# A change to a kernel

A Trainium2 kernel in raw Bass. Each change is traced through the code before it is run; then its result is given, and at the end why.

## The inputs

From the reference program:

~~~python
kernel_name = 'mk_flamingo_gated_d1_seqx_r8_361fb1'
~~~

The reference program's inputs, by name, type and shape:

~~~text
x: float32 [8, 128, 512]
ctx_4096: float32 [8, 128, 512]
mask_BxSxS2_bk0: bool [8, 128, 128]
g_xattn: float32 [1]
g_ffn: float32 [1]
L0_xattn_position_bias: float32 [32, 128, 128]
L0_xattn_ln_weight: float32 [512]
L0_xattn_w_q: float32 [4096, 512]
L0_xattn_w_k: float32 [4096, 512]
L0_xattn_w_v: float32 [4096, 512]
L0_xattn_w_out: float32 [512, 4096]
L0_ffn_W_base: float32 [512, 512]
L0_ffn_b_base: float32 [512]
L0_ffn_W_router: float32 [8, 512]
L0_ffn_A: float32 [8, 16, 512]
L0_ffn_B: float32 [8, 512, 16]
~~~

## The kernel

This version passes the check below. Parts that the changes do not touch are left out, as marked.

~~~python
from contextlib import ExitStack
import concourse.bass as bass
from concourse import mybir
F32 = mybir.dt.float32
F32R = mybir.dt.float32r
U8 = mybir.dt.uint8
U32 = mybir.dt.uint32
ALU = mybir.AluOpType
ACT = mybir.ActivationFunctionType
AX = mybir.AxisListType
P = 128
B = 8
D = 512
DC = D // P
H = 32
HALF = B // 2
W = HALF * P
PAIRS = H // 2
STEPS = 4 * PAIRS
E = 8
R = 16
ER = E * R
EPS = 1e-5
SCALING = 32 / R
MASKED = 1e30
def flamingo_block(nc, x, ctx_t, mask, gates, bias, ln_w, w_qk, w_v, w_o, w_base, w_lora, w_up, b_base, out):
    stack = ExitStack()
    with stack:
        def sb(name, shape, dt=F32):
            return stack.enter_context(nc.sbuf_tensor(name, shape, dt))
        def sem(name):
            return stack.enter_context(nc.semaphore(name))
        acc = sb("acc", [P, B, D])
        res = sb("res", [P, B, D])
# ... lines 35 to 42 left out
        raw_qk = sb("raw_qk", [P, 2, 2 * D])
        raw_v = sb("raw_v", [P, 2 * D])
        raw_o = sb("raw_o", [P, 2 * D])
# ... lines 46 to 55 left out
        sc = sb("sc", [P, W])
        pr = sb("pr", [P, W])
# ... lines 58 to 60 left out
        bm = sb("bm", [P, HALF, P])
        mask8 = sb("mask8", [P, B, P], U8)
        mneg = sb("mneg", [P, B, P])
        allowed = sb("allowed", [P, B])
        ident = sb("ident", [P, P])
        lnw = sb("lnw", [P, DC])
        gate = sb("gate", [P, 2])
        tg = sb("tg", [P, 2])
        half_pow = sb("half_pow", [P, HALF])
        stats = sb("stats", [P, B, 6])
        mv = sb("mv", [P, B, 2])
        var_e = sb("var_e", [P, B])
        rstd = sb("rstd", [P, B])
        rms = sb("rms", [P, B])
        nmax = sb("nmax", [P, HALF])
        sums = sb("sums", [P, HALF])
        rinv = sb("rinv", [P, HALF])
# ... lines 78 to 88 left out
        bb = sb("bb", [P, D])
        ps_q, ps_k, ps_s, ps_t, ps_v, ps_a, ps_o0, ps_o1 = [
            stack.enter_context(nc.psum_tensor(f"ps_{n}", [P, W], F32))
            for n in ("q", "k", "s", "t", "v", "a", "o0", "o1")]
        ps_o = [ps_o0, ps_o1]
        ps_x = [[ps_s, ps_t, ps_o0, ps_o1],
                [ps_a, ps_t, ps_o0, ps_o1]]
        ps_x1 = [ps_t, ps_q, ps_s, ps_v, ps_t, ps_o1, ps_t, ps_o1]
        ps_lora = [ps_k, ps_q]
        ps_base = [ps_s, ps_v, ps_a, ps_o0]
        x_in = [sem("x_in0"), sem("x_in1")]
        ctx_in = [sem("ctx_in0"), sem("ctx_in1")]
        mask_in, small_in, bb_in = sem("mask_in"), sem("small_in"), sem("bb_in")
        wqk_in = [sem("wqk_in0"), sem("wqk_in1")]
        wv_in, wo_in, bias_in = sem("wv_in"), sem("wo_in"), sem("bias_in")
        res_in, ffn_in = sem("res_in"), sem("ffn_in")
        stored = sem("stored")
        ident_zero, ident_ok, consts_ok, pool_chain = sem("ident_zero"), sem("ident_ok"), sem("consts_ok"), sem("pool_chain")
        mneg_ok, allowed_ok, tanh_ok = sem("mneg_ok"), sem("allowed_ok"), sem("tanh_ok")
        bn_ok, mv_ok, scales_ok, xr_ok = sem("bn_ok"), sem("mv_ok"), sem("scales_ok"), sem("xr_ok")
        xr_used, xt_hi_ok, xt_lo_ok = sem("xr_used"), sem("xt_hi_ok"), sem("xt_lo_ok")
        ct_hi_ok, ct_lo_ok = sem("ct_hi_ok"), sem("ct_lo_ok")
        wqk_hi_ok = [sem("wqk_hi_ok0"), sem("wqk_hi_ok1")]
        wqk_lo_ok = [sem("wqk_lo_ok0"), sem("wqk_lo_ok1")]
        wv_hi_ok, wv_lo_ok, wo_hi_ok, wo_lo_ok = sem("wv_hi_ok"), sem("wv_lo_ok"), sem("wo_hi_ok"), sem("wo_lo_ok")
# ... lines 114 to 116 left out
        at_hi_ok, at_lo_ok = sem("at_hi_ok"), sem("at_lo_ok")
        bm_ok, biased, nmax_ok, exp_ok, inv_ok, pr_ok, acc_ok = [
            sem(n) for n in ("bm_ok", "biased", "nmax_ok", "exp_ok", "inv_ok", "pr_ok", "acc_ok")]
        x1_ok, bn1_ok, mv1_ok, rstd1_ok, x1n_ok = [sem(n) for n in ("x1_ok", "bn1_ok", "mv1_ok", "rstd1_ok", "x1n_ok")]
        x1t_ps, x1t_hi_ok, x1t_lo_ok = sem("x1t_ps"), sem("x1t_hi_ok"), sem("x1t_lo_ok")
        bg_ok, x1b_ok = sem("bg_ok"), sem("x1b_ok")
        ffn_hi_ok, ffn_lo_ok = sem("ffn_hi_ok"), sem("ffn_lo_ok")
        lora_ps, base_ps, route, lexp_ok, hw_ok = [sem(n) for n in ("lora_ps", "base_ps", "route", "lexp_ok", "hw_ok")]
        hwt_ps, hwt_hi_ok, hwt_lo_ok, y_ps, y_ok = [sem(n) for n in ("hwt_ps", "hwt_hi_ok", "hwt_lo_ok", "y_ps", "y_ok")]
        ctx_raw = res[:, :, :].rearrange("p b d -> p (b d)").rearrange("p (h c n) -> p h c n", h=2, c=DC)
        xr_buf = [sc, pr]
        base_hi = wqk_hi[:, :, :].rearrange("p h n -> p (h n)").rearrange("p (c n) -> p c n", c=DC)
        base_lo = wqk_lo[:, :, :].rearrange("p h n -> p (h n)").rearrange("p (c n) -> p c n", c=DC)
        LW = ER + E
        lora_hi = wv_hi[:, :, :].rearrange("p c n -> p (c n)")[:, 0:DC * LW].rearrange("p (c n) -> p c n", c=DC)
        lora_lo = wv_lo[:, :, :].rearrange("p c n -> p (c n)")[:, 0:DC * LW].rearrange("p (c n) -> p c n", c=DC)
        up_hi, up_lo = q_hi, q_lo
        hw = bm[:, :, :]
        ROUTE_SHIFTED = 4
        ROUTE_STEPS = 24
        def wqk(w, hp, which, c):
            at = (which * DC + c) * P
            return w[:, hp, at:at + P]
        def three_passes(pe, dst, pairs, first=True, last=True):
# ... lines 141 to 146 left out
        def batches(i):
            return (2 * i, 2 * i + 1)
        block = stack.enter_context(nc.Block())
        @block.sync
        def _(sp):
            sp.dma_start(acc[:, 0:HALF, :], x[:, 0:HALF, :]).then_inc(x_in[0], 16)
            sp.dma_start(raw_v[:, :], w_v[0, :, :]).then_inc(wv_in, 16)
            sp.dma_start(raw_qk[:, 0, :], w_qk[0, :, :]).then_inc(wqk_in[0], 16)
            sp.dma_start(acc[:, HALF:B, :], x[:, HALF:B, :]).then_inc(x_in[1], 16)
            sp.dma_start(raw_qk[:, 1, :], w_qk[1, :, :]).then_inc(wqk_in[1], 16)
            sp.dma_start(bias_sb[:, :, :], bias[0, :, :, :]).then_inc(bias_in, 16)
            sp.dma_start(raw_o[:, :], w_o[0, :, :]).then_inc(wo_in, 16)
            sp.dma_start(bb[:, :], b_base).then_inc(bb_in, 16)
            with sp.Fori(0, PAIRS - 1) as i:
                sp.wait_ge(wv_lo_ok, i + 1)
                sp.dma_start(raw_v[:, :], w_v[i + 1, :, :]).then_inc(wv_in, 16)
                for hp in range(2):
                    sp.wait_ge(wqk_lo_ok[hp], i + 1)
                    sp.dma_start(raw_qk[:, hp, :], w_qk[2 * i + (2 + hp), :, :]).then_inc(wqk_in[hp], 16)
                sp.wait_ge(wo_lo_ok, i + 1)
                sp.dma_start(raw_o[:, :], w_o[i + 1, :, :]).then_inc(wo_in, 16)
                sp.wait_ge(bm_ok, 4 * i + 4)
                sp.dma_start(bias_sb[:, :, :], bias[i + 1, :, :, :]).then_inc(bias_in, 16)
            sp.wait_ge(ct_lo_ok, 2)
            sp.dma_start(res[:, :, :], x).then_inc(res_in, 16)
            sp.wait_ge(wqk_lo_ok[0], PAIRS)
            sp.wait_ge(wqk_lo_ok[1], PAIRS)
            sp.dma_start(raw_qk[:, :, :].rearrange("p h n -> p (h n)"), w_base).then_inc(ffn_in, 16)
            sp.wait_ge(wv_lo_ok, PAIRS)
            sp.dma_start(raw_v[:, 0:DC * LW], w_lora).then_inc(ffn_in, 16)
            sp.wait_ge(wo_lo_ok, PAIRS)
            sp.dma_start(raw_o[:, 0:D], w_up).then_inc(ffn_in, 16)
            for t in range(B):
                sp.wait_ge(y_ok, t + 1)
                sp.dma_start(out[:, t, :], acc[:, t, :]).then_inc(stored, 16)
            sp.wait_ge(stored, 16 * B)
        @block.gpsimd
        def _(pool):
            pool.memset(ident[:, :], 0.0).then_inc(ident_zero, 1)
            pool.wait_ge(ident_zero, 1)
            pool.affine_select(out=ident[:, :], in_=ident[:, :], compare_op=ALU.not_equal, fill=1.0,
                               base=0, pattern=[[-1, P]], channel_multiplier=1).then_inc(ident_ok, 1)
            for e in range(E):
                pool.memset(expert[:, e:e + 1], float(e)).then_inc(consts_ok, 1)
            pool.memset(half_pow[:, :], -0.5).then_inc(consts_ok, 1)
            pool.wait_ge(consts_ok, E + 1)
            steps = [0]
            def link(op):
                op.then_inc(pool_chain, 1)
                steps[0] += 1
                pool.wait_ge(pool_chain, steps[0])
            def rsqrt(dst, src):
                link(pool.tensor_scalar(src, src, EPS, 0.0, ALU.add, ALU.add))
                return pool.tensor_tensor(dst, src, half_pow[:, :], ALU.pow)
            for h in range(2):
                own = slice(HALF * h, HALF * h + HALF)
                pool.wait_ge(mv_ok, HALF * h + HALF)
                link(pool.tensor_copy(var_e[:, own], mv[:, own, 1]))
                link(rsqrt(rstd[:, own], var_e[:, own]))
                link(pool.tensor_tensor(rms[:, own], rstd[:, own], rstd[:, own], ALU.mult))
                link(pool.tensor_tensor(rms[:, own], rms[:, own], mv[:, own, 1], ALU.mult))
                link(pool.tensor_scalar(rms[:, own], rms[:, own], EPS, 0.0, ALU.add, ALU.add))
                pool.tensor_tensor(rms[:, own], rms[:, own], half_pow[:, :], ALU.pow).then_inc(scales_ok, 1)
                if h == 0:
                    pool.wait_ge(mask_in, 16)
                    pool.tensor_scalar(mneg[:, :, :], mask8[:, :, :], -1.0, MASKED, ALU.add, ALU.mult).then_inc(mneg_ok, 1)
                    pool.wait_ge(mneg_ok, 1)
            def mask_step(s, j, g):
                if j == 0:
                    pool.wait_ge(bias_in, 16 * g + 16)
                own = slice(HALF * (j // 2), HALF * (j // 2) + HALF)
                head_bias = bias_sb[:, j % 2:j % 2 + 1, :].to_broadcast([P, HALF, P])
                pool.tensor_tensor(bm[:, :, :], head_bias, mneg[:, own, :], ALU.add).then_inc(bm_ok, 1)
            mask_step(0, 0, 0)
            pool.wait_ge(biased, 1)
            mask_step(1, 1, 0)
            with pool.Fori(0, PAIRS - 1) as i:
                for n, (j, g) in enumerate(((2, i), (3, i), (0, i + 1), (1, i + 1))):
                    s = 4 * i + (2 + n)
                    pool.wait_ge(biased, s)
                    mask_step(s, j, g)
            for s in range(STEPS - 2, STEPS):
                pool.wait_ge(biased, s)
                mask_step(s, s % 4, PAIRS - 1)
            for h in range(2):
                own = slice(HALF * h, HALF * h + HALF)
                pool.wait_ge(mv1_ok, HALF * h + HALF)
                link(pool.tensor_copy(var_e[:, own], mv[:, own, 1]))
                rsqrt(rstd[:, own], var_e[:, own]).then_inc(rstd1_ok, 1)
                if h == 0:
                    pool.wait_ge(bg_ok, 1)
                pool.wait_ge(x1n_ok, HALF * h + HALF)
                for t in range(HALF * h, HALF * h + HALF):
                    pool.tensor_tensor(res[:, t, :], res[:, t, :], bb[:, :], ALU.add).then_inc(x1b_ok, 1)
        @block.scalar
        def _(act):
            act.dma_start(ctx_raw[:, 0, :, :], ctx_t[0, :, :, :]).then_inc(ctx_in[0], 16)
            act.dma_start(lnw[:, :], ln_w).then_inc(small_in, 16)
            act.dma_start(gate[:, :], gates).then_inc(small_in, 16)
            act.dma_start(ctx_raw[:, 1, :, :], ctx_t[1, :, :, :]).then_inc(ctx_in[1], 16)
            act.dma_start(mask8[:, :, :], mask).then_inc(mask_in, 16)
            def ctx_part(h):
                act.wait_ge(ctx_in[h], 16)
                act.activation(ct_hi[:, :, W * h:W * h + W], ctx_raw[:, h, :, :], ACT.Copy).then_inc(ct_hi_ok, 1)
            def split_wqk(hp, g):
                act.wait_ge(wqk_in[hp], 16 * g + 16)
                act.activation(wqk_hi[:, hp, :], raw_qk[:, hp, :], ACT.Copy).then_inc(wqk_hi_ok[hp], 1)
            def split_wv(g):
                act.wait_ge(wv_in, 16 * g + 16)
                act.activation(wv_hi[:, :, :], raw_v[:, :], ACT.Copy).then_inc(wv_hi_ok, 1)
# ... lines 257 to 259 left out
            def split_q(s):
                act.wait_ge(q_ps, s + 1)
                act.activation(q_hi[:, :], ps_q[:, :], ACT.Copy).then_inc(q_hi_ok, 1)
            def split_k(s):
                act.wait_ge(k_ps, s + 1)
                act.activation(k_hi[:, :], ps_k[:, :], ACT.Copy).then_inc(k_hi_ok, 1)
            def split_v(u, i):
                act.wait_ge(v_ps, u + 1)
                act.activation(v_hi[:, 2 * i:2 * i + 2, :], ps_v[:, :], ACT.Copy).then_inc(v_hi_ok, 1)
            def scale_tokens(h):
                act.wait_ge(scales_ok, h + 1)
                for t in range(HALF * h, HALF * h + HALF):
                    act.wait_ge(acc_ok, t + 1)
                    if t >= 2:
                        act.wait_ge(xr_used, t - 1)
                    act.activation(xr_buf[t % 2][:, :], acc[:, t, :], ACT.Copy, scale=rms[:, t:t + 1]).then_inc(xr_ok, 1)
            def token_hi(h):
                act.wait_ge(xr_used, HALF * h + HALF)
                for c in range(DC):
                    act.activation(xt_hi[:, c, W * h:W * h + W], ps_x[h][c][:, :], ACT.Copy,
                                   scale=lnw[:, c:c + 1]).then_inc(xt_hi_ok, 1)
            ctx_part(0)
            split_wv(0)
            split_wqk(0, 0)
            split_v(0, 0)
            split_v(1, 1)
            split_k(0)
            act.wait_ge(small_in, 32)
            scale_tokens(0)
            token_hi(0)
            split_q(0)
            act.activation(tg[:, :], gate[:, :], ACT.Tanh).then_inc(tanh_ok, 1)
            ctx_part(1)
            split_wqk(1, 0)
            scale_tokens(1)
            token_hi(1)
            def slot(s, j, g, qk=True, v=True):
                if j == 2 and v:
                    act.wait_ge(v_ps, s + 2)
                    split_wv(g + 1)
                act.wait_ge(nmax_ok, s + 1)
                for k in range(HALF):
                    own = slice(P * k, P * k + P)
                    last = act.activation(pr[:, own], sc[:, own], ACT.Exp, bias=nmax[:, k:k + 1], accum_out=sums[:, k:k + 1])
                last.then_inc(exp_ok, 1)
                if qk:
                    split_q(s + 1)
                if j == 2:
                    split_wo(g)
                if qk:
                    split_k(s + 1)
                act.wait_ge(t_ps, s + 1)
                act.activation(pt_hi[:, :], ps_t[:, :], ACT.Copy).then_inc(pt_hi_ok, 1)
                if j >= 2 and v:
                    split_wqk(j - 2, g + 1)
                if v:
                    split_v(s + 2, (j + 2) % 4)
                act.wait_ge(a_ps, s + 1)
                act.activation(at_hi[:, j, :], ps_a[:, :], ACT.Copy).then_inc(at_hi_ok, 1)
# ... lines 319 to 322 left out
                slot(4 * i + 3, 3, i)
                slot(4 * i + 4, 0, i + 1)
                slot(4 * i + 5, 1, i + 1)
            slot(STEPS - 2, 2, PAIRS - 1, v=False)
            act.wait_ge(ffn_in, 48)
            act.activation(lora_hi, raw_v[:, 0:DC * LW], ACT.Copy).then_inc(ffn_hi_ok, 1)
            slot(STEPS - 1, 3, PAIRS - 1, qk=False, v=False)
            act.activation(base_hi, raw_qk[:, :, :].rearrange("p h n -> p (h n)"), ACT.Copy).then_inc(ffn_hi_ok, 1)
            act.activation(up_hi[:, :], raw_o[:, 0:D], ACT.Copy).then_inc(ffn_hi_ok, 1)
            def x1_hi(h):
                for t in range(HALF * h, HALF * h + HALF):
# ... lines 334 to 348 left out
        def _(ve):
            def lo(dst, src, hi):
                return ve.tensor_tensor(dst, src, hi.bitcast(F32), ALU.subtract)
            def moments(h, src, bn_sem, mv_sem, before=None):
                for t in range(HALF * h, HALF * h + HALF):
                    if before:
                        before(t)
                    ve.bn_stats(stats[:, t, :], src[:, t, :]).then_inc(bn_sem, 1)
                    ve.wait_ge(bn_sem, t + 1)
                    ve.bn_aggr(mv[:, t, :], stats[:, t, :]).then_inc(mv_sem, 1)
            def center(h):
                ve.wait_ge(mv_ok, HALF * h + HALF)
                ve.wait_ge(scales_ok, h + 1)
                for t in range(HALF * h, HALF * h + HALF):
                    ve.tensor_scalar(acc[:, t, :], acc[:, t, :], mv[:, t, 0:1], rstd[:, t:t + 1],
                                     ALU.subtract, ALU.mult).then_inc(acc_ok, 1)
            def ctx_part(h):
                ve.wait_ge(ct_hi_ok, h + 1)
                lo(ct_lo[:, :, W * h:W * h + W], ctx_raw[:, h, :, :], ct_hi[:, :, W * h:W * h + W]).then_inc(ct_lo_ok, 1)
            def split_wqk(hp, g):
                ve.wait_ge(wqk_hi_ok[hp], g + 1)
                lo(wqk_lo[:, hp, :], raw_qk[:, hp, :], wqk_hi[:, hp, :]).then_inc(wqk_lo_ok[hp], 1)
            def split_wv(g):
                ve.wait_ge(wv_hi_ok, g + 1)
                lo(wv_lo[:, :, :], raw_v[:, :].rearrange("p (c n) -> p c n", c=DC), wv_hi[:, :, :]).then_inc(wv_lo_ok, 1)
# ... lines 374 to 376 left out
            def split_q(s):
                ve.wait_ge(q_hi_ok, s + 1)
                lo(q_lo[:, :], ps_q[:, :], q_hi[:, :]).then_inc(q_lo_ok, 1)
            def split_k(s):
                ve.wait_ge(k_hi_ok, s + 1)
                lo(k_lo[:, :], ps_k[:, :], k_hi[:, :]).then_inc(k_lo_ok, 1)
            def split_v(u, i):
                ve.wait_ge(v_hi_ok, u + 1)
                own = slice(2 * i, 2 * i + 2)
                lo(v_lo[:, own, :], ps_v[:, :].rearrange("p (b n) -> p b n", b=2), v_hi[:, own, :]).then_inc(v_lo_ok, 1)
            def token_lo(h):
                for c in range(DC):
                    ve.wait_ge(xt_hi_ok, DC * h + c + 1)
                    own = slice(W * h, W * h + W)
                    ve.scalar_tensor_tensor(xt_lo[:, c, own], ps_x[h][c][:, :], lnw[:, c:c + 1],
                                            xt_hi[:, c, own].bitcast(F32), ALU.mult, ALU.subtract).then_inc(xt_lo_ok, 1)
            def accumulate(w, i):
                for n, t in enumerate(batches(i)):
                    ve.wait_ge(o_ps, 2 * w + (n + 1))
                    ve.tensor_tensor(acc[:, t, :], ps_o[n][:, :], acc[:, t, :], ALU.add).then_inc(acc_ok, 1)
            ve.wait_ge(x_in[0], 16)
            moments(0, acc, bn_ok, mv_ok)
            ctx_part(0)
            split_wv(0)
            center(0)
            split_wqk(0, 0)
            split_v(0, 0)
            split_v(1, 1)
            split_k(0)
            ve.wait_ge(small_in, 32)
            token_lo(0)
            split_q(0)
            ve.wait_ge(x_in[1], 16)
            moments(1, acc, bn_ok, mv_ok)
            ctx_part(1)
            split_wqk(1, 0)
            center(1)
            ve.wait_ge(mask_in, 16)
            ve.tensor_reduce(allowed[:, :], mask8[:, :, :], AX.X, ALU.max).then_inc(allowed_ok, 1)
            ve.wait_ge(allowed_ok, 1)
            token_lo(1)
            def slot(s, j, g, qk=True, v=True, o=True):
                ve.wait_ge(s_ps, s + 1)
                ve.wait_ge(bm_ok, s + 1)
                ve.tensor_tensor(sc[:, :], ps_s[:, :], bm[:, :, :].rearrange("p b k -> p (b k)"), ALU.add).then_inc(biased, 1)
                ve.wait_ge(biased, s + 1)
                ve.tensor_reduce(nmax[:, :], sc[:, :].rearrange("p (b k) -> p b k", b=HALF), AX.X, ALU.max,
                                 negate=True).then_inc(nmax_ok, 1)
                if j == 2 and v:
                    split_wv(g + 1)
                ve.wait_ge(exp_ok, s + 1)
                ve.reciprocal(rinv[:, :], sums[:, :]).then_inc(inv_ok, 1)
                ve.wait_ge(inv_ok, s + 1)
                for k in range(HALF):
                    own = slice(P * k, P * k + P)
                    t = HALF * (j // 2) + k
                    last = ve.tensor_scalar(pr[:, own], pr[:, own], rinv[:, k:k + 1], allowed[:, t:t + 1],
                                            ALU.mult, ALU.mult)
                last.then_inc(pr_ok, 1)
                if qk:
                    split_q(s + 1)
                if j == 2:
                    split_wo(g)
                if qk:
                    split_k(s + 1)
                ve.wait_ge(pt_hi_ok, s + 1)
                lo(pt_lo[:, :], ps_t[:, :], pt_hi[:, :]).then_inc(pt_lo_ok, 1)
                if j >= 2 and v:
                    split_wqk(j - 2, g + 1)
                if v:
                    split_v(s + 2, (j + 2) % 4)
                ve.wait_ge(at_hi_ok, s + 1)
                lo(at_lo[:, j, :], ps_a[:, :], at_hi[:, j, :]).then_inc(at_lo_ok, 1)
                if o:
                    accumulate(s - 2, (j + 2) % 4)
            slot(0, 0, 0, o=False)
            slot(1, 1, 0, o=False)
            with ve.Fori(0, PAIRS - 1) as i:
                slot(4 * i + 2, 2, i)
                slot(4 * i + 3, 3, i)
                slot(4 * i + 4, 0, i + 1)
                slot(4 * i + 5, 1, i + 1)
            slot(STEPS - 2, 2, PAIRS - 1, v=False)
            ve.wait_ge(ffn_hi_ok, 1)
            lo(lora_lo, raw_v[:, 0:DC * LW].rearrange("p (c n) -> p c n", c=DC), lora_hi).then_inc(ffn_lo_ok, 1)
            slot(STEPS - 1, 3, PAIRS - 1, qk=False, v=False)
            def residual(h):
                def add(t):
                    ve.scalar_tensor_tensor(res[:, t, :], acc[:, t, :], tg[:, 0:1], res[:, t, :],
                                            ALU.mult, ALU.add).then_inc(x1_ok, 1)
                    ve.wait_ge(x1_ok, t + 1)
                moments(h, res, bn1_ok, mv1_ok, add)
            def center1(h):
                ve.wait_ge(rstd1_ok, h + 1)
                for t in range(HALF * h, HALF * h + HALF):
                    ve.tensor_scalar(acc[:, t, :], res[:, t, :], mv[:, t, 0:1], rstd[:, t:t + 1],
                                     ALU.subtract, ALU.mult).then_inc(x1n_ok, 1)
            def x1_lo(h):
                for t in range(HALF * h, HALF * h + HALF):
                    ve.wait_ge(x1t_hi_ok, t + 1)
                    own = slice(P * t, P * t + P)
                    lo(xt_lo[:, :, own], ps_x1[t][:, :].rearrange("p (c n) -> p c n", c=DC),
                       xt_hi[:, :, own]).then_inc(x1t_lo_ok, 1)
            steps = [0]
            def link(op, wait=True):
                op.then_inc(route, 1)
                steps[0] += 1
                if wait:
                    ve.wait_ge(route, steps[0])
# ... lines 486 to 524 left out
            def finish(h):
                for t in range(HALF * h, HALF * h + HALF):
                    ve.wait_ge(y_ps, t + 1)
                    ve.wait_ge(x1b_ok, t + 1)
                    ve.scalar_tensor_tensor(acc[:, t, :], ps_base[t % 4][:, :], tg[:, 1:2], res[:, t, :],
                                            ALU.mult, ALU.add).then_inc(y_ok, 1)
            ve.wait_ge(tanh_ok, 1)
            ve.wait_ge(res_in, 16)
            residual(0)
            accumulate(STEPS - 2, 2)
            ve.wait_ge(bb_in, 16)
            ve.tensor_scalar(bb[:, :], bb[:, :], tg[:, 1:2], None, ALU.mult).then_inc(bg_ok, 1)
            center1(0)
            accumulate(STEPS - 1, 3)
            ve.wait_ge(ffn_hi_ok, 3)
            lo(base_lo, raw_qk[:, :, :].rearrange("p h n -> p (h n)").rearrange("p (c n) -> p c n", c=DC), base_hi).then_inc(ffn_lo_ok, 1)
            lo(up_lo[:, :], raw_o[:, 0:D], up_hi[:, :]).then_inc(ffn_lo_ok, 1)
            x1_lo(0)
            residual(1)
            routing(0)
            center1(1)
            x1_lo(1)
# ... lines 547 to 552 left out
        def _(pe):
# ... lines 554 to 561 left out
            def values(i):
                for n, t in enumerate(batches(i)):
                    own = slice(P * t, P * t + P)
                    last = three_passes(pe, ps_v[:, 2 * P * n:2 * P * n + 2 * P],
                                        [((ct_hi[:, c, own], ct_lo[:, c, own]), (wv_hi[:, c, :], wv_lo[:, c, :]))
                                         for c in range(DC)])
                last.then_inc(v_ps, 1)
            def output(i):
                for n, t in enumerate(batches(i)):
                    own = slice(P * (t % HALF), P * (t % HALF) + P)
                    first = 2 * (t // HALF)
                    three_passes(pe, ps_o[n][:, :],
                                 [((at_hi[:, first + hp, own], at_lo[:, first + hp, own]),
                                   (wo_hi[:, hp, :], wo_lo[:, hp, :])) for hp in range(2)]).then_inc(o_ps, 1)
            def first_transposes(h):
                for t in range(HALF * h, HALF * h + HALF):
                    pe.wait_ge(xr_ok, t + 1)
                    for c in range(DC):
                        last = pe.transpose(ps_x[h][c][:, P * (t % HALF):P * (t % HALF) + P],
                                            xr_buf[t % 2][:, P * c:P * c + P], ident[:, :])
                    last.then_inc(xr_used, 1)
            pe.wait_ge(ct_lo_ok, 1)
            pe.wait_ge(wv_lo_ok, 1)
            values(0)
            pe.wait_ge(v_lo_ok, 1)
            values(1)
            pe.wait_ge(wqk_lo_ok[0], 1)
            keys(0)
            pe.wait_ge(ident_ok, 1)
            first_transposes(0)
            pe.wait_ge(xt_lo_ok, DC)
            queries(0)
            first_transposes(1)
            def slot(s, j, g, qk=True, v=True, o=True, start=False):
                nxt, ahead = (j + 1) % 4, (j + 2) % 4
                pe.wait_ge(q_lo_ok, s + 1)
                pe.wait_ge(k_lo_ok, s + 1)
# ... lines 599 to 620 left out
                if v:
                    if ahead == 0:
                        pe.wait_ge(wv_lo_ok, g + 2)
                    values(ahead)
                pe.wait_ge(pt_lo_ok, s + 1)
                pe.wait_ge(at_lo_ok, s)
                for k in range(HALF):
                    own = slice(P * k, P * k + P)
# ... lines 629 to 641 left out
                slot(4 * i + 3, 3, i)
                slot(4 * i + 4, 0, i + 1)
                slot(4 * i + 5, 1, i + 1)
            slot(STEPS - 2, 2, PAIRS - 1, v=False)
            slot(STEPS - 1, 3, PAIRS - 1, qk=False, v=False)
            def x1_transposes(h):
                for t in range(HALF * h, HALF * h + HALF):
                    pe.wait_ge(x1n_ok, t + 1)
                    if t >= HALF + 2:
                        pe.wait_ge(x1t_lo_ok, t - 1)
                    for c in range(DC):
                        last = pe.transpose(ps_x1[t][:, P * c:P * c + P], acc[:, t, P * c:P * c + P], ident[:, :])
                    last.then_inc(x1t_ps, 1)
            def tokens(t):
                own = slice(P * t, P * t + P)
# ... lines 657 to 680 left out
            def up(h):
                pe.wait_ge(hwt_lo_ok, h + 1)
                for t in range(HALF * h, HALF * h + HALF):
                    own = slice(P * (t % HALF), P * (t % HALF) + P)
                    three_passes(pe, ps_base[t % 4][:, :], [((pt_hi[:, own], pt_lo[:, own]), (up_hi[:, :], up_lo[:, :]))],
                                 first=False).then_inc(y_ps, 1)
            pe.wait_ge(at_lo_ok, STEPS)
            pe.wait_ge(acc_ok, B + 2 * STEPS - 4)
            output(2)
            x1_transposes(0)
            pe.wait_ge(acc_ok, B + 2 * STEPS - 2)
            output(3)
            pe.wait_ge(ffn_lo_ok, 3)
            lora(0)
# ... lines 695 to 712 left out
    lora_in = np.concatenate([a(L0_ffn_A).reshape(ER, D), a(L0_ffn_W_router)], axis=0)
# ... lines 714 to 728 left out
def kernel(**inputs):
# ... lines 730 to 734 left out
    for name, array in _layouts(**inputs).items():
        array = np.ascontiguousarray(array)
        arrays[f"in_{name}"] = array
        args[name] = nc.dram_tensor(f"in_{name}", array.shape, mybir.dt.from_np(array.dtype), kind="ExternalInput").ap()
    args["out"] = nc.dram_tensor("out_y", (P, B, D), F32, kind="ExternalOutput").ap()
# ... lines 740 to 743 left out
~~~

## The check

Each version is built for the chip and then run in the instruction-level simulator with its race detector on. The run must end, and the outputs must be finite and agree with the reference within bounds. A version can fail by a data race, a semaphore race, a deadlock, NaN or inf, wrong values, a read of memory that it has not written, or a refusal by the build. The simulator fills memory that was never written with NaN and refuses most reads of bytes that still belong to an earlier tile.

## Change 1, to the kernel above

~~~diff
--- before.py
+++ after.py
@@ -66,12 +66,11 @@
         lnw = sb("lnw", [P, DC])
         gate = sb("gate", [P, 2])
         tg = sb("tg", [P, 2])
-        half_pow = sb("half_pow", [P, HALF])
+        half_pow = sb("half_pow", [P, 2, HALF])
         stats = sb("stats", [P, B, 6])
         mv = sb("mv", [P, B, 2])
-        var_e = sb("var_e", [P, B])
-        rstd = sb("rstd", [P, B])
-        rms = sb("rms", [P, B])
+        scales = sb("scales", [P, 2, B])
+        shift = sb("shift", [P, B])
         nmax = sb("nmax", [P, HALF])
         sums = sb("sums", [P, HALF])
         rinv = sb("rinv", [P, HALF])
@@ -101,11 +100,11 @@
         mask_in, small_in, bb_in = sem("mask_in"), sem("small_in"), sem("bb_in")
         wqk_in = [sem("wqk_in0"), sem("wqk_in1")]
         wv_in, wo_in, bias_in = sem("wv_in"), sem("wo_in"), sem("bias_in")
-        res_in, ffn_in = sem("res_in"), sem("ffn_in")
+        lora_in, base_in, up_in = sem("lora_in"), sem("base_in"), sem("up_in")
         stored = sem("stored")
         ident_zero, ident_ok, consts_ok, pool_chain = sem("ident_zero"), sem("ident_ok"), sem("consts_ok"), sem("pool_chain")
         mneg_ok, allowed_ok, tanh_ok = sem("mneg_ok"), sem("allowed_ok"), sem("tanh_ok")
-        bn_ok, mv_ok, scales_ok, xr_ok = sem("bn_ok"), sem("mv_ok"), sem("scales_ok"), sem("xr_ok")
+        bn_ok, mv_ok, scales_ok, xr_ok, ln_ok = [sem(n) for n in ("bn_ok", "mv_ok", "scales_ok", "xr_ok", "ln_ok")]
         xr_used, xt_hi_ok, xt_lo_ok = sem("xr_used"), sem("xt_hi_ok"), sem("xt_lo_ok")
         ct_hi_ok, ct_lo_ok = sem("ct_hi_ok"), sem("ct_lo_ok")
         wqk_hi_ok = [sem("wqk_hi_ok0"), sem("wqk_hi_ok1")]
@@ -117,21 +116,21 @@
         at_hi_ok, at_lo_ok = sem("at_hi_ok"), sem("at_lo_ok")
         bm_ok, biased, nmax_ok, exp_ok, inv_ok, pr_ok, acc_ok = [
             sem(n) for n in ("bm_ok", "biased", "nmax_ok", "exp_ok", "inv_ok", "pr_ok", "acc_ok")]
-        x1_ok, bn1_ok, mv1_ok, rstd1_ok, x1n_ok = [sem(n) for n in ("x1_ok", "bn1_ok", "mv1_ok", "rstd1_ok", "x1n_ok")]
+        bn1_ok, mv1_ok, rstd1_ok, x1n_ok = [sem(n) for n in ("bn1_ok", "mv1_ok", "rstd1_ok", "x1n_ok")]
         x1t_ps, x1t_hi_ok, x1t_lo_ok = sem("x1t_ps"), sem("x1t_hi_ok"), sem("x1t_lo_ok")
         bg_ok, x1b_ok = sem("bg_ok"), sem("x1b_ok")
         ffn_hi_ok, ffn_lo_ok = sem("ffn_hi_ok"), sem("ffn_lo_ok")
         lora_ps, base_ps, route, lexp_ok, hw_ok = [sem(n) for n in ("lora_ps", "base_ps", "route", "lexp_ok", "hw_ok")]
         hwt_ps, hwt_hi_ok, hwt_lo_ok, y_ps, y_ok = [sem(n) for n in ("hwt_ps", "hwt_hi_ok", "hwt_lo_ok", "y_ps", "y_ok")]
         ctx_raw = res[:, :, :].rearrange("p b d -> p (b d)").rearrange("p (h c n) -> p h c n", h=2, c=DC)
-        xr_buf = [sc, pr]
+        xr_buf = [sc[:, :], pr[:, :], raw_o[:, 0:D], raw_o[:, D:2 * D]]
         base_hi = wqk_hi[:, :, :].rearrange("p h n -> p (h n)").rearrange("p (c n) -> p c n", c=DC)
         base_lo = wqk_lo[:, :, :].rearrange("p h n -> p (h n)").rearrange("p (c n) -> p c n", c=DC)
         LW = ER + E
         lora_hi = wv_hi[:, :, :].rearrange("p c n -> p (c n)")[:, 0:DC * LW].rearrange("p (c n) -> p c n", c=DC)
         lora_lo = wv_lo[:, :, :].rearrange("p c n -> p (c n)")[:, 0:DC * LW].rearrange("p (c n) -> p c n", c=DC)
         up_hi, up_lo = q_hi, q_lo
-        hw = bm[:, :, :]
+        hw = bm
         ROUTE_SHIFTED = 4
         ROUTE_STEPS = 24
         def wqk(w, hp, which, c):
@@ -151,12 +150,14 @@
         def _(sp):
             sp.dma_start(acc[:, 0:HALF, :], x[:, 0:HALF, :]).then_inc(x_in[0], 16)
             sp.dma_start(raw_v[:, :], w_v[0, :, :]).then_inc(wv_in, 16)
+            sp.dma_start(acc[:, HALF:B, :], x[:, HALF:B, :]).then_inc(x_in[1], 16)
             sp.dma_start(raw_qk[:, 0, :], w_qk[0, :, :]).then_inc(wqk_in[0], 16)
-            sp.dma_start(acc[:, HALF:B, :], x[:, HALF:B, :]).then_inc(x_in[1], 16)
             sp.dma_start(raw_qk[:, 1, :], w_qk[1, :, :]).then_inc(wqk_in[1], 16)
+            sp.dma_start(mask8[:, :, :], mask).then_inc(mask_in, 16)
             sp.dma_start(bias_sb[:, :, :], bias[0, :, :, :]).then_inc(bias_in, 16)
+            sp.dma_start(bb[:, :], b_base).then_inc(bb_in, 16)
+            sp.wait_ge(xr_used, B)
             sp.dma_start(raw_o[:, :], w_o[0, :, :]).then_inc(wo_in, 16)
-            sp.dma_start(bb[:, :], b_base).then_inc(bb_in, 16)
             with sp.Fori(0, PAIRS - 1) as i:
                 sp.wait_ge(wv_lo_ok, i + 1)
                 sp.dma_start(raw_v[:, :], w_v[i + 1, :, :]).then_inc(wv_in, 16)
@@ -167,18 +168,16 @@
                 sp.dma_start(raw_o[:, :], w_o[i + 1, :, :]).then_inc(wo_in, 16)
                 sp.wait_ge(bm_ok, 4 * i + 4)
                 sp.dma_start(bias_sb[:, :, :], bias[i + 1, :, :, :]).then_inc(bias_in, 16)
-            sp.wait_ge(ct_lo_ok, 2)
-            sp.dma_start(res[:, :, :], x).then_inc(res_in, 16)
+            sp.wait_ge(wv_lo_ok, PAIRS)
+            sp.dma_start(raw_v[:, 0:DC * LW], w_lora).then_inc(lora_in, 16)
             sp.wait_ge(wqk_lo_ok[0], PAIRS)
             sp.wait_ge(wqk_lo_ok[1], PAIRS)
-            sp.dma_start(raw_qk[:, :, :].rearrange("p h n -> p (h n)"), w_base).then_inc(ffn_in, 16)
-            sp.wait_ge(wv_lo_ok, PAIRS)
-            sp.dma_start(raw_v[:, 0:DC * LW], w_lora).then_inc(ffn_in, 16)
+            sp.dma_start(raw_qk[:, :, :].rearrange("p h n -> p (h n)"), w_base).then_inc(base_in, 16)
             sp.wait_ge(wo_lo_ok, PAIRS)
-            sp.dma_start(raw_o[:, 0:D], w_up).then_inc(ffn_in, 16)
+            sp.dma_start(raw_o[:, 0:D], w_up).then_inc(up_in, 16)
             for t in range(B):
                 sp.wait_ge(y_ok, t + 1)
-                sp.dma_start(out[:, t, :], acc[:, t, :]).then_inc(stored, 16)
+                sp.dma_start(out[:, t, :], res[:, t, :]).then_inc(stored, 16)
             sp.wait_ge(stored, 16 * B)
         @block.gpsimd
         def _(pool):
@@ -188,29 +187,26 @@
                                base=0, pattern=[[-1, P]], channel_multiplier=1).then_inc(ident_ok, 1)
             for e in range(E):
                 pool.memset(expert[:, e:e + 1], float(e)).then_inc(consts_ok, 1)
-            pool.memset(half_pow[:, :], -0.5).then_inc(consts_ok, 1)
+            pool.memset(half_pow[:, :, :], -0.5).then_inc(consts_ok, 1)
             pool.wait_ge(consts_ok, E + 1)
             steps = [0]
             def link(op):
                 op.then_inc(pool_chain, 1)
                 steps[0] += 1
                 pool.wait_ge(pool_chain, steps[0])
-            def rsqrt(dst, src):
-                link(pool.tensor_scalar(src, src, EPS, 0.0, ALU.add, ALU.add))
-                return pool.tensor_tensor(dst, src, half_pow[:, :], ALU.pow)
             for h in range(2):
                 own = slice(HALF * h, HALF * h + HALF)
                 pool.wait_ge(mv_ok, HALF * h + HALF)
-                link(pool.tensor_copy(var_e[:, own], mv[:, own, 1]))
-                link(rsqrt(rstd[:, own], var_e[:, own]))
-                link(pool.tensor_tensor(rms[:, own], rstd[:, own], rstd[:, own], ALU.mult))
-                link(pool.tensor_tensor(rms[:, own], rms[:, own], mv[:, own, 1], ALU.mult))
-                link(pool.tensor_scalar(rms[:, own], rms[:, own], EPS, 0.0, ALU.add, ALU.add))
-                pool.tensor_tensor(rms[:, own], rms[:, own], half_pow[:, :], ALU.pow).then_inc(scales_ok, 1)
-                if h == 0:
-                    pool.wait_ge(mask_in, 16)
-                    pool.tensor_scalar(mneg[:, :, :], mask8[:, :, :], -1.0, MASKED, ALU.add, ALU.mult).then_inc(mneg_ok, 1)
-                    pool.wait_ge(mneg_ok, 1)
+                mean, var = mv[:, own, 0], mv[:, own, 1]
+                link(pool.tensor_scalar(scales[:, 0, own], var, EPS, 0.0, ALU.add, ALU.add))
+                link(pool.tensor_scalar(scales[:, 1, own], scales[:, 0, own], EPS, 0.0, ALU.mult, ALU.add))
+                link(pool.tensor_tensor(scales[:, 1, own], scales[:, 1, own], var, ALU.add))
+                link(pool.tensor_tensor(scales[:, :, own], scales[:, :, own], half_pow[:, :, :], ALU.pow))
+                link(pool.tensor_tensor(shift[:, own], mean, scales[:, 1, own], ALU.mult))
+                pool.tensor_scalar(shift[:, own], shift[:, own], -1.0, 0.0, ALU.mult, ALU.add).then_inc(scales_ok, 1)
+            pool.wait_ge(mask_in, 16)
+            pool.tensor_scalar(mneg[:, :, :], mask8[:, :, :], -1.0, MASKED, ALU.add, ALU.mult).then_inc(mneg_ok, 1)
+            pool.wait_ge(mneg_ok, 1)
             def mask_step(s, j, g):
                 if j == 0:
                     pool.wait_ge(bias_in, 16 * g + 16)
@@ -231,20 +227,19 @@
             for h in range(2):
                 own = slice(HALF * h, HALF * h + HALF)
                 pool.wait_ge(mv1_ok, HALF * h + HALF)
-                link(pool.tensor_copy(var_e[:, own], mv[:, own, 1]))
-                rsqrt(rstd[:, own], var_e[:, own]).then_inc(rstd1_ok, 1)
+                link(pool.tensor_scalar(scales[:, 0, own], mv[:, own, 1], EPS, 0.0, ALU.add, ALU.add))
+                pool.tensor_tensor(scales[:, 0, own], scales[:, 0, own], half_pow[:, 0, :], ALU.pow).then_inc(rstd1_ok, 1)
                 if h == 0:
                     pool.wait_ge(bg_ok, 1)
                 pool.wait_ge(x1n_ok, HALF * h + HALF)
                 for t in range(HALF * h, HALF * h + HALF):
-                    pool.tensor_tensor(res[:, t, :], res[:, t, :], bb[:, :], ALU.add).then_inc(x1b_ok, 1)
+                    pool.tensor_tensor(acc[:, t, :], acc[:, t, :], bb[:, :], ALU.add).then_inc(x1b_ok, 1)
         @block.scalar
         def _(act):
             act.dma_start(ctx_raw[:, 0, :, :], ctx_t[0, :, :, :]).then_inc(ctx_in[0], 16)
             act.dma_start(lnw[:, :], ln_w).then_inc(small_in, 16)
             act.dma_start(gate[:, :], gates).then_inc(small_in, 16)
             act.dma_start(ctx_raw[:, 1, :, :], ctx_t[1, :, :, :]).then_inc(ctx_in[1], 16)
-            act.dma_start(mask8[:, :, :], mask).then_inc(mask_in, 16)
             def ctx_part(h):
                 act.wait_ge(ctx_in[h], 16)
                 act.activation(ct_hi[:, :, W * h:W * h + W], ctx_raw[:, h, :, :], ACT.Copy).then_inc(ct_hi_ok, 1)
@@ -269,10 +264,10 @@
             def scale_tokens(h):
                 act.wait_ge(scales_ok, h + 1)
                 for t in range(HALF * h, HALF * h + HALF):
-                    act.wait_ge(acc_ok, t + 1)
-                    if t >= 2:
-                        act.wait_ge(xr_used, t - 1)
-                    act.activation(xr_buf[t % 2][:, :], acc[:, t, :], ACT.Copy, scale=rms[:, t:t + 1]).then_inc(xr_ok, 1)
+                    if h == 1:
+                        act.wait_ge(xr_used, t - HALF + 1)
+                    act.activation(xr_buf[t % HALF], acc[:, t, :], ACT.Identity, bias=shift[:, t:t + 1],
+                                   scale=scales[:, 1, t:t + 1]).then_inc(xr_ok, 1)
             def token_hi(h):
                 act.wait_ge(xr_used, HALF * h + HALF)
                 for c in range(DC):
@@ -280,18 +275,18 @@
                                    scale=lnw[:, c:c + 1]).then_inc(xt_hi_ok, 1)
             ctx_part(0)
             split_wv(0)
+            scale_tokens(0)
             split_wqk(0, 0)
             split_v(0, 0)
+            act.wait_ge(small_in, 32)
+            token_hi(0)
+            scale_tokens(1)
             split_v(1, 1)
             split_k(0)
-            act.wait_ge(small_in, 32)
-            scale_tokens(0)
-            token_hi(0)
-            split_q(0)
             act.activation(tg[:, :], gate[:, :], ACT.Tanh).then_inc(tanh_ok, 1)
             ctx_part(1)
+            split_q(0)
             split_wqk(1, 0)
-            scale_tokens(1)
             token_hi(1)
             def slot(s, j, g, qk=True, v=True):
                 if j == 2 and v:
@@ -323,11 +318,13 @@
                 slot(4 * i + 3, 3, i)
                 slot(4 * i + 4, 0, i + 1)
                 slot(4 * i + 5, 1, i + 1)
+            act.wait_ge(lora_in, 16)
+            act.activation(lora_hi, raw_v[:, 0:DC * LW], ACT.Copy).then_inc(ffn_hi_ok, 1)
             slot(STEPS - 2, 2, PAIRS - 1, v=False)
-            act.wait_ge(ffn_in, 48)
-            act.activation(lora_hi, raw_v[:, 0:DC * LW], ACT.Copy).then_inc(ffn_hi_ok, 1)
+            act.wait_ge(base_in, 16)
+            act.activation(base_hi, raw_qk[:, :, :].rearrange("p h n -> p (h n)"), ACT.Copy).then_inc(ffn_hi_ok, 1)
             slot(STEPS - 1, 3, PAIRS - 1, qk=False, v=False)
-            act.activation(base_hi, raw_qk[:, :, :].rearrange("p h n -> p (h n)"), ACT.Copy).then_inc(ffn_hi_ok, 1)
+            act.wait_ge(up_in, 16)
             act.activation(up_hi[:, :], raw_o[:, 0:D], ACT.Copy).then_inc(ffn_hi_ok, 1)
             def x1_hi(h):
                 for t in range(HALF * h, HALF * h + HALF):
@@ -349,19 +346,22 @@
         def _(ve):
             def lo(dst, src, hi):
                 return ve.tensor_tensor(dst, src, hi.bitcast(F32), ALU.subtract)
-            def moments(h, src, bn_sem, mv_sem, before=None):
-                for t in range(HALF * h, HALF * h + HALF):
-                    if before:
-                        before(t)
-                    ve.bn_stats(stats[:, t, :], src[:, t, :]).then_inc(bn_sem, 1)
+            def moments(batch_range, bn_sem, mv_sem):
+                for t in batch_range:
+                    ve.bn_stats(stats[:, t, :], acc[:, t, :]).then_inc(bn_sem, 1)
+                for t in batch_range:
                     ve.wait_ge(bn_sem, t + 1)
                     ve.bn_aggr(mv[:, t, :], stats[:, t, :]).then_inc(mv_sem, 1)
-            def center(h):
-                ve.wait_ge(mv_ok, HALF * h + HALF)
-                ve.wait_ge(scales_ok, h + 1)
-                for t in range(HALF * h, HALF * h + HALF):
-                    ve.tensor_scalar(acc[:, t, :], acc[:, t, :], mv[:, t, 0:1], rstd[:, t:t + 1],
-                                     ALU.subtract, ALU.mult).then_inc(acc_ok, 1)
+            def start_sum(h):
+                ve.wait_ge(tanh_ok, 1)
+                ve.wait_ge(xr_ok, HALF * h + HALF)
+                for t in range(HALF * h, HALF * h + HALF):
+                    ve.tensor_scalar(res[:, t, :], acc[:, t, :], mv[:, t, 0:1], scales[:, 0, t:t + 1],
+                                     ALU.subtract, ALU.mult).then_inc(ln_ok, 1)
+                for t in range(HALF * h, HALF * h + HALF):
+                    ve.wait_ge(ln_ok, t + 1)
+                    ve.scalar_tensor_tensor(acc[:, t, :], res[:, t, :], tg[:, 0:1], acc[:, t, :],
+                                            ALU.mult, ALU.add).then_inc(acc_ok, 1)
             def ctx_part(h):
                 ve.wait_ge(ct_hi_ok, h + 1)
                 lo(ct_lo[:, :, W * h:W * h + W], ctx_raw[:, h, :, :], ct_hi[:, :, W * h:W * h + W]).then_inc(ct_lo_ok, 1)
@@ -393,29 +393,28 @@
             def accumulate(w, i):
                 for n, t in enumerate(batches(i)):
                     ve.wait_ge(o_ps, 2 * w + (n + 1))
-                    ve.tensor_tensor(acc[:, t, :], ps_o[n][:, :], acc[:, t, :], ALU.add).then_inc(acc_ok, 1)
+                    ve.scalar_tensor_tensor(acc[:, t, :], ps_o[n][:, :], tg[:, 0:1], acc[:, t, :],
+                                            ALU.mult, ALU.add).then_inc(acc_ok, 1)
             ve.wait_ge(x_in[0], 16)
-            moments(0, acc, bn_ok, mv_ok)
+            moments(range(0, HALF), bn_ok, mv_ok)
             ctx_part(0)
             split_wv(0)
-            center(0)
+            ve.wait_ge(x_in[1], 16)
+            moments(range(HALF, B), bn_ok, mv_ok)
             split_wqk(0, 0)
             split_v(0, 0)
+            ve.wait_ge(small_in, 32)
+            token_lo(0)
             split_v(1, 1)
             split_k(0)
-            ve.wait_ge(small_in, 32)
-            token_lo(0)
+            ctx_part(1)
             split_q(0)
-            ve.wait_ge(x_in[1], 16)
-            moments(1, acc, bn_ok, mv_ok)
-            ctx_part(1)
             split_wqk(1, 0)
-            center(1)
             ve.wait_ge(mask_in, 16)
             ve.tensor_reduce(allowed[:, :], mask8[:, :, :], AX.X, ALU.max).then_inc(allowed_ok, 1)
+            token_lo(1)
             ve.wait_ge(allowed_ok, 1)
-            token_lo(1)
-            def slot(s, j, g, qk=True, v=True, o=True):
+            def slot(s, j, g, qk=True, v=True, o=True, while_exp=None, while_pt=None, after_pt=None):
                 ve.wait_ge(s_ps, s + 1)
                 ve.wait_ge(bm_ok, s + 1)
                 ve.tensor_tensor(sc[:, :], ps_s[:, :], bm[:, :, :].rearrange("p b k -> p (b k)"), ALU.add).then_inc(biased, 1)
@@ -424,6 +423,8 @@
                                  negate=True).then_inc(nmax_ok, 1)
                 if j == 2 and v:
                     split_wv(g + 1)
+                if while_exp:
+                    while_exp()
                 ve.wait_ge(exp_ok, s + 1)
                 ve.reciprocal(rinv[:, :], sums[:, :]).then_inc(inv_ok, 1)
                 ve.wait_ge(inv_ok, s + 1)
@@ -439,8 +440,12 @@
                     split_wo(g)
                 if qk:
                     split_k(s + 1)
+                if while_pt:
+                    while_pt()
                 ve.wait_ge(pt_hi_ok, s + 1)
                 lo(pt_lo[:, :], ps_t[:, :], pt_hi[:, :]).then_inc(pt_lo_ok, 1)
+                if after_pt:
+                    after_pt()
                 if j >= 2 and v:
                     split_wqk(j - 2, g + 1)
                 if v:
@@ -450,26 +455,26 @@
                 if o:
                     accumulate(s - 2, (j + 2) % 4)
             slot(0, 0, 0, o=False)
+            start_sum(0)
             slot(1, 1, 0, o=False)
+            start_sum(1)
             with ve.Fori(0, PAIRS - 1) as i:
                 slot(4 * i + 2, 2, i)
                 slot(4 * i + 3, 3, i)
                 slot(4 * i + 4, 0, i + 1)
                 slot(4 * i + 5, 1, i + 1)
-            slot(STEPS - 2, 2, PAIRS - 1, v=False)
+            slot(STEPS - 2, 2, PAIRS - 1, v=False, o=False, after_pt=lambda: accumulate(STEPS - 4, 0))
             ve.wait_ge(ffn_hi_ok, 1)
             lo(lora_lo, raw_v[:, 0:DC * LW].rearrange("p (c n) -> p c n", c=DC), lora_hi).then_inc(ffn_lo_ok, 1)
-            slot(STEPS - 1, 3, PAIRS - 1, qk=False, v=False)
-            def residual(h):
-                def add(t):
-                    ve.scalar_tensor_tensor(res[:, t, :], acc[:, t, :], tg[:, 0:1], res[:, t, :],
-                                            ALU.mult, ALU.add).then_inc(x1_ok, 1)
-                    ve.wait_ge(x1_ok, t + 1)
-                moments(h, res, bn1_ok, mv1_ok, add)
+            accumulate(STEPS - 3, 1)
+            ve.wait_ge(acc_ok, B + 2 * (STEPS - 2))
+            slot(STEPS - 1, 3, PAIRS - 1, qk=False, v=False, o=False,
+                 while_exp=lambda: moments(range(0, 2), bn1_ok, mv1_ok),
+                 while_pt=lambda: moments(range(2, HALF), bn1_ok, mv1_ok))
             def center1(h):
                 ve.wait_ge(rstd1_ok, h + 1)
                 for t in range(HALF * h, HALF * h + HALF):
-                    ve.tensor_scalar(acc[:, t, :], res[:, t, :], mv[:, t, 0:1], rstd[:, t:t + 1],
+                    ve.tensor_scalar(res[:, t, :], acc[:, t, :], mv[:, t, 0:1], scales[:, 0, t:t + 1],
                                      ALU.subtract, ALU.mult).then_inc(x1n_ok, 1)
             def x1_lo(h):
                 for t in range(HALF * h, HALF * h + HALF):
@@ -526,21 +531,19 @@
                 for t in range(HALF * h, HALF * h + HALF):
                     ve.wait_ge(y_ps, t + 1)
                     ve.wait_ge(x1b_ok, t + 1)
-                    ve.scalar_tensor_tensor(acc[:, t, :], ps_base[t % 4][:, :], tg[:, 1:2], res[:, t, :],
+                    ve.scalar_tensor_tensor(res[:, t, :], ps_base[t % 4][:, :], tg[:, 1:2], acc[:, t, :],
                                             ALU.mult, ALU.add).then_inc(y_ok, 1)
-            ve.wait_ge(tanh_ok, 1)
-            ve.wait_ge(res_in, 16)
-            residual(0)
-            accumulate(STEPS - 2, 2)
             ve.wait_ge(bb_in, 16)
             ve.tensor_scalar(bb[:, :], bb[:, :], tg[:, 1:2], None, ALU.mult).then_inc(bg_ok, 1)
             center1(0)
-            accumulate(STEPS - 1, 3)
             ve.wait_ge(ffn_hi_ok, 3)
             lo(base_lo, raw_qk[:, :, :].rearrange("p h n -> p (h n)").rearrange("p (c n) -> p c n", c=DC), base_hi).then_inc(ffn_lo_ok, 1)
             lo(up_lo[:, :], raw_o[:, 0:D], up_hi[:, :]).then_inc(ffn_lo_ok, 1)
             x1_lo(0)
-            residual(1)
+            accumulate(STEPS - 2, 2)
+            accumulate(STEPS - 1, 3)
+            ve.wait_ge(acc_ok, B + 2 * STEPS)
+            moments(range(HALF, B), bn1_ok, mv1_ok)
             routing(0)
             center1(1)
             x1_lo(1)
@@ -578,21 +581,21 @@
                     pe.wait_ge(xr_ok, t + 1)
                     for c in range(DC):
                         last = pe.transpose(ps_x[h][c][:, P * (t % HALF):P * (t % HALF) + P],
-                                            xr_buf[t % 2][:, P * c:P * c + P], ident[:, :])
+                                            xr_buf[t % HALF][:, P * c:P * c + P], ident[:, :])
                     last.then_inc(xr_used, 1)
             pe.wait_ge(ct_lo_ok, 1)
             pe.wait_ge(wv_lo_ok, 1)
             values(0)
+            pe.wait_ge(ident_ok, 1)
+            first_transposes(0)
             pe.wait_ge(v_lo_ok, 1)
             values(1)
             pe.wait_ge(wqk_lo_ok[0], 1)
             keys(0)
-            pe.wait_ge(ident_ok, 1)
-            first_transposes(0)
             pe.wait_ge(xt_lo_ok, DC)
             queries(0)
             first_transposes(1)
-            def slot(s, j, g, qk=True, v=True, o=True, start=False):
+            def slot(s, j, g, qk=True, v=True, o=True, start=False, before_attention=None):
                 nxt, ahead = (j + 1) % 4, (j + 2) % 4
                 pe.wait_ge(q_lo_ok, s + 1)
                 pe.wait_ge(k_lo_ok, s + 1)
@@ -622,6 +625,8 @@
                     if ahead == 0:
                         pe.wait_ge(wv_lo_ok, g + 2)
                     values(ahead)
+                if before_attention:
+                    before_attention()
                 pe.wait_ge(pt_lo_ok, s + 1)
                 pe.wait_ge(at_lo_ok, s)
                 for k in range(HALF):
@@ -642,15 +647,21 @@
                 slot(4 * i + 3, 3, i)
                 slot(4 * i + 4, 0, i + 1)
                 slot(4 * i + 5, 1, i + 1)
-            slot(STEPS - 2, 2, PAIRS - 1, v=False)
-            slot(STEPS - 1, 3, PAIRS - 1, qk=False, v=False)
+            def output_60():
+                pe.wait_ge(wo_lo_ok, PAIRS)
+                pe.wait_ge(acc_ok, B + 2 * (STEPS - 4))
+                output(0)
+            slot(STEPS - 2, 2, PAIRS - 1, v=False, o=False, before_attention=output_60)
+            pe.wait_ge(acc_ok, B + 2 * (STEPS - 3))
+            output(1)
+            slot(STEPS - 1, 3, PAIRS - 1, qk=False, v=False, o=False)
             def x1_transposes(h):
                 for t in range(HALF * h, HALF * h + HALF):
                     pe.wait_ge(x1n_ok, t + 1)
                     if t >= HALF + 2:
                         pe.wait_ge(x1t_lo_ok, t - 1)
                     for c in range(DC):
-                        last = pe.transpose(ps_x1[t][:, P * c:P * c + P], acc[:, t, P * c:P * c + P], ident[:, :])
+                        last = pe.transpose(ps_x1[t][:, P * c:P * c + P], res[:, t, P * c:P * c + P], ident[:, :])
                     last.then_inc(x1t_ps, 1)
             def tokens(t):
                 own = slice(P * t, P * t + P)
@@ -684,11 +695,11 @@
                     own = slice(P * (t % HALF), P * (t % HALF) + P)
                     three_passes(pe, ps_base[t % 4][:, :], [((pt_hi[:, own], pt_lo[:, own]), (up_hi[:, :], up_lo[:, :]))],
                                  first=False).then_inc(y_ps, 1)
+            x1_transposes(0)
             pe.wait_ge(at_lo_ok, STEPS)
-            pe.wait_ge(acc_ok, B + 2 * STEPS - 4)
+            pe.wait_ge(acc_ok, B + 2 * (STEPS - 2))
             output(2)
-            x1_transposes(0)
-            pe.wait_ge(acc_ok, B + 2 * STEPS - 2)
+            pe.wait_ge(acc_ok, B + 2 * (STEPS - 1))
             output(3)
             pe.wait_ge(ffn_lo_ok, 3)
             lora(0)
~~~

### Trace

1. The hunks in order.
- `half_pow` becomes [P,2,HALF]; `scales` and `shift` replace `var_e`, `rstd` and `rms`.
- `ffn_in` splits into `lora_in`, `base_in` and `up_in`; `ln_ok` is new; `x1_ok` and `res_in` go.
- `xr_buf` has four slots: `sc`, `pr` and the two halves of `raw_o`. `hw = bm`.
- sync: loads reordered, the mask moves here, `w_o` waits `xr_used` 8, the `x` reload goes, outputs leave from `res`.
- gpsimd: new scale arithmetic, `mneg` after both halves, `bb` added into `acc`.
- scalar: one affine per token from raw `acc`; prologue reordered; lora and base splits earlier.
- vector: `center` becomes `start_sum`; the sum is kept in `acc`; tail reordered.
- tensor: transposes earlier, outputs 60 and 61 moved, `x1_transposes(0)` ahead of `output(2)`.

2. Arithmetic. `scales[:, 0]` = v+e, and `scales[:, 1]` = e(v+e)+v, both raised to -0.5. The old product rstd·rms is 1/sqrt((v+e)(v/(v+e)+e)) = 1/sqrt(v+e(v+e)), the same. `shift` = -mean·scale. The old result tg·(LN+sum)+x equals tg·LN+x plus tg times each output. In `finish`, `ps_base`·tg1 + (`acc`+`bb`) is also unchanged.

3. Operands. The pow is [P,2,4] against [P,2,4] in SBUF on gpsimd, and every dependent step passes through `link`. The final `shift` op increments `scales_ok` after the linked pow. ACTIVATE takes a [P,1] scale and bias, which the Trainium skill states for ScalarE. Space: 112 bytes per partition out (three 32-byte tensors and the 16-byte `half_pow`), 128 in. Growth is 16 bytes.

4. First statistics. Does scalar read `acc` before the load? vector waits `x_in`, then `bn_stats`, `bn_ok` t+1, `bn_aggr`. gpsimd waits `mv_ok` 4 or 8 and scalar waits `scales_ok` 1 or 2. The chain covers both the load and the scales.

5. Transpose buffers. Tokens 0..3 fill four fresh slots. Token 4 waits `xr_used` 1 and token 7 waits 4. `raw_o` is loaded only at `xr_used` 8. `sc` is next written after `s_ps` 1, a matmul behind all transposes; MATMULs complete in program order. `pr` follows through `nmax_ok`.

6. Does the prologue deadlock? tensor: `values(0)`, transposes 0..3, `values(1)`, `keys(0)`, `queries(0)`, transposes 4..7. scalar reaches `scale_tokens(0)` after `ctx_part(0)` and `split_wv(0)`; vector does both moments before `split_wqk(0,0)`, so `scales_ok` reaches 2. `token_hi(0)` needs `xr_used` 4, ahead of `values(1)`, which needs `v_lo_ok` 1, and vector's `split_v(0,0)` needs only scalar's, placed before `token_hi(0)`. `queries(0)` needs `xt_lo_ok` 4 from `token_lo(0)`. scalar's `split_q(0)` comes later than everything `queries` needs. `w_o` is wanted first in slot 2. No cycle.

7. PSUM in the prologue. Transposes 4..7 rewrite `ps_t`, `ps_o0` and `ps_o1`, behind `xt_lo_ok` 4, so both readers of the first set are finished.

8. `start_sum`. `res` aliases `ctx_raw`. Scalar's reads end before `ct_hi_ok`, which vector waited on; vector's own reads precede in its queue the op that increments `biased`, and vector waits for `biased` 1 in slot 0. Raw `acc` is overwritten only after `xr_ok` 4 or 8, the last scalar readers. The dependent second pass waits `ln_ok` t+1. `scales` is covered through `xr_ok`. `tg` waits `tanh_ok`.

9. Counts. `acc_ok` is 4 after `start_sum(0)` and 8 after the second, the former base. Slot 2 adds batches 0 and 1 to make 10; slot 61 ends with w=59 at 8+120=128. Tensor's wait inside slot 2 for the first output is left out. The printed tail formulas are consistent with a wait of B+2w.

10. `output_60`. It stands before `pe.wait_ge(at_lo_ok, s)`. Can it read `at_lo[:, 1]` of slot 61 too early? It waits `acc_ok` 128, incremented by `accumulate(59)`, which vector issues after slot 61's `at_lo`. VectorE's queue is strict FIFO and the later increment follows that op. `at_hi` is ordered by vector's `at_hi_ok` wait. `wo_lo_ok` 16 comes from slot 62's `split_wo`, before vector's `after_pt`, so no cycle forms. `accumulate(60)` waits `o_ps` 121 and 122; `output(1)` waits 130; `accumulate(61)` makes 132, and vector waits 132 before moments of batches 0..3.

11. Reused weights. `lora_hi` overwrites `wv_hi` after scalar's slot 61, where `split_v(63)` waited `v_ps` 64. `base_hi` overwrites `wqk_hi` after slot 62, where q and k of 63 were received. `up_hi` follows slot 63 and its `t_ps` 64. Each raw load has its own semaphore and waits for the low split. `ffn_hi_ok` remains lora, base, up.

12. Second norm. `mv1_ok` 4 arrives inside slot 63; gpsimd issues `rstd1_ok` before waiting `bg_ok`, so `center1(0)` proceeds. gpsimd changes `acc` 0..3 only after `x1n_ok` 4; vector then touches `acc` 4..7, disjoint bytes.

13. `x1_transposes(0)` writes `ps_t`, `ps_q`, `ps_s` and `ps_v` after `x1n_ok`, issued behind slot 63's last reads. `x1_lo(0)` needs these transposes, and they now precede `output(2)`. Then `accumulate(62)` gives 134, `output(3)` runs, `accumulate(63)` gives 136, and vector waits 136.

14. One lost implication. Formerly `accumulate(63)` preceded `base_lo` and `up_lo`, so `ffn_lo_ok` 3 also meant `ps_o0` had been read. Now those splits come first. `ps_base[3]` is `ps_o0`. Can the base matmul of token 3 overwrite it before `accumulate(63)` reads? `lora(0)` uses `ps_k` and `ps_q`, which are safe. `base` and the calls after `lora(0)` are left out; whether they wait on `acc_ok` or on something after routing cannot be read. `ps_o1` is safe, since `x1_transposes(1)` waits `x1n_ok` 5, behind `accumulate(63)`. This stays a possible PSUM race, neither shown nor excluded.

15. `finish` writes `res` after `y_ps` and `x1b_ok`; the store waits `y_ok`. `hw = bm` is indexed in lines left out.

16. Weighing. No printed line yields a certain fault. The riskiest printed access is `output_60` reading `at_lo` ahead of its named wait, closed by `acc_ok` 128. The risk that remains open is `ps_o0` in step 14, a data race if nothing in the left-out lines orders it. The forecast is a pass, with that reservation.

Verdict before the run: it passes the check (chance of passing: 61 in 100).

### Result

The version passed the check.

## Why change 1 passed

A near version failed with a semaphore race:

~~~text
SemaphoreRace: Activation (I-415) waits for semaphore $112 ffn_in >= 16, which can be met by SP (I-109) (incremented it to 16) and also by SP (I-111) (incremented it to 32): on hardware the wait may pass after either.
~~~

From that version to this one (the hunks that bear on the fault; 2 others are left out):

~~~diff
--- before.py
+++ after.py
@@ -101,5 +101,5 @@
         wqk_in = [sem("wqk_in0"), sem("wqk_in1")]
         wv_in, wo_in, bias_in = sem("wv_in"), sem("wo_in"), sem("bias_in")
-        ffn_in = sem("ffn_in")
+        lora_in, base_in, up_in = sem("lora_in"), sem("base_in"), sem("up_in")
         stored = sem("stored")
         ident_zero, ident_ok, consts_ok, pool_chain = sem("ident_zero"), sem("ident_ok"), sem("consts_ok"), sem("pool_chain")
@@ -169,11 +169,11 @@
                 sp.wait_ge(bm_ok, 4 * i + 4)
                 sp.dma_start(bias_sb[:, :, :], bias[i + 1, :, :, :]).then_inc(bias_in, 16)
+            sp.wait_ge(wv_lo_ok, PAIRS)
+            sp.dma_start(raw_v[:, 0:DC * LW], w_lora).then_inc(lora_in, 16)
             sp.wait_ge(wqk_lo_ok[0], PAIRS)
             sp.wait_ge(wqk_lo_ok[1], PAIRS)
-            sp.dma_start(raw_qk[:, :, :].rearrange("p h n -> p (h n)"), w_base).then_inc(ffn_in, 16)
-            sp.wait_ge(wv_lo_ok, PAIRS)
-            sp.dma_start(raw_v[:, 0:DC * LW], w_lora).then_inc(ffn_in, 16)
+            sp.dma_start(raw_qk[:, :, :].rearrange("p h n -> p (h n)"), w_base).then_inc(base_in, 16)
             sp.wait_ge(wo_lo_ok, PAIRS)
-            sp.dma_start(raw_o[:, 0:D], w_up).then_inc(ffn_in, 16)
+            sp.dma_start(raw_o[:, 0:D], w_up).then_inc(up_in, 16)
             for t in range(B):
                 sp.wait_ge(y_ok, t + 1)
@@ -319,10 +319,11 @@
                 slot(4 * i + 4, 0, i + 1)
                 slot(4 * i + 5, 1, i + 1)
-            act.wait_ge(ffn_in, 16)
+            act.wait_ge(lora_in, 16)
             act.activation(lora_hi, raw_v[:, 0:DC * LW], ACT.Copy).then_inc(ffn_hi_ok, 1)
             slot(STEPS - 2, 2, PAIRS - 1, v=False)
-            act.wait_ge(ffn_in, 48)
+            act.wait_ge(base_in, 16)
             act.activation(base_hi, raw_qk[:, :, :].rearrange("p h n -> p (h n)"), ACT.Copy).then_inc(ffn_hi_ok, 1)
             slot(STEPS - 1, 3, PAIRS - 1, qk=False, v=False)
+            act.wait_ge(up_in, 16)
             act.activation(up_hi[:, :], raw_o[:, 0:D], ACT.Copy).then_inc(ffn_hi_ok, 1)
             def x1_hi(h):
~~~

The riskiest point is the moved `lora_hi` split. `act.wait_ge(lora_in, 16)` must mean that `w_lora` has landed in `raw_v`. In this version only the `w_lora` load increments `lora_in`, once by 16, so the wait has a single possible source. `base_in` and `up_in` work the same way.

The near version shows what this prevents. All three loads incremented `ffn_in`, the base load was issued first, and scalar waited for only 16 before reading `raw_v`. The message says `ffn_in >= 16` "can be met by SP (I-109)" "and also by SP (I-111)"; these are likely the base and lora loads. The base load alone could open the wait. The Trainium skill's DMA page also says that two loads in flight on one semaphore fill each other's count, since up to 16 engines post their increments independently, so 16 then names no load.

The passing kernel before the change also shared `ffn_in`, but waited for 48, the total of all three, before any split. Splitting that wait, with nothing ordering the loads' increments among themselves, is what required separate semaphores. The deciding rule is the message's, supported by that page: no wait may be met by an increment that it does not count, and among DMA loads such an increment is safe only when it is ordered after the wait or after the increments that the wait counts.

Vector's `acc_ok` waits of 132 and 136 in change 1 order `accumulate` before `moments`. The printed hunks of the near diff do not show them, and no run shown here leaves them out alone.

The trace in hindsight. Step 11 decided it, with "Each raw load has its own semaphore"; it did not spell out that a shared count could be met by the base load. The recounts hold: 112 bytes out against 128 in, `acc_ok` 128, 130, 132, 134 and 136, `o_ps` 121 and 122.

The last step put `output_60` and `ps_o0` first and left out the semaphore sharing. Step 9 rested partly on tensor's unprinted waits in `slot`, and step 14 on the unprinted base and routing lines. The pass shows that the simulator found no race on `ps_o0`; the ordering line remains unprinted, and the chip was not run.

To carry over. When a wait for the total of several DMA loads is split into earlier waits for single loads, check that each wait's semaphore is incremented by the load it stands for and by no other that the wait does not count, unless the other increment is ordered after the wait or after the increments that the wait counts.
